# A change to a kernel

A Trainium2 kernel in raw Bass for eight cores. Each change is traced through the code before it is run; then its result is given, and at the end why.

## The inputs

The reference program's inputs, by name, type and shape, before any split over the cores:

~~~text
L0_attn_u: float32 [8, 1024, 512]
L0_attn_in_w: float32 [512, 1536]
L0_attn_in_b: float32 [1536]
L0_attn_short_w: float32 [1536, 3]
L0_attn_short_b: float32 [1536]
L0_attn_mlp_w1: float32 [3, 64]
L0_attn_mlp_b1: float32 [64]
L0_attn_mlp_w2: float32 [64, 64]
L0_attn_mlp_b2: float32 [64]
L0_attn_mlp_w3: float32 [64, 64]
L0_attn_mlp_b3: float32 [64]
L0_attn_mlp_wo: float32 [64, 512]
L0_attn_freq: float32 [1, 64]
L0_attn_filt_bias: float32 [512]
L0_attn_out_w: float32 [512, 512]
L0_attn_out_b: float32 [512]
L0_ffn_router_w: float32 [16, 512]
L0_ffn_router_b: float32 [16]
L0_ffn_w1: float32 [2048, 512]
L0_ffn_b1: float32 [2048]
L0_ffn_w2: float32 [512, 2048]
L0_ffn_b2: float32 [512]
~~~

## The kernel

This version passes the check below. Parts that the changes do not touch are left out, as marked.

~~~python
from contextlib import ExitStack
import numpy as np
import concourse.bass as bass
from concourse import mybir
F32 = mybir.dt.float32
F16 = mybir.dt.float16
ALU = mybir.AluOpType
ACT = mybir.ActivationFunctionType
AX_X = mybir.AxisListType.X
P = 128
NCORES, L, D = 8, 1024, 512
NI, FILT = 3 * D, 64
KD = D // P
NG = D // P
NJ = NI // P
NT = L // P
HF = 512
NCH, NTT = L // HF, HF // P
HID, NE, TOPK = 2048, 16, 4
EPS = 1e-5
NHALF, W = 2, D // 2
GH = NG // NHALF
NPOS = 8
NPAIR = NPOS // 2
FREQ = (0, 2, 4, 6, 1, 3, 5, 7)
# ... lines 26 to 32 stand in the diff
    with ctx:
        def sb(name, offset, shape, dt):
            return nc.alloc_sbuf_tensor_at(name, shape, dt, offset=offset)
        def sem(name):
            return ctx.enter_context(nc.semaphore(name))
        def wait(eng, s, n):
            if n > 0:
                eng.wait_ge(s, n)
        K = 1024
        XS = 384
        XT = XS + 16 * K
        INW = XT + 16 * K
        R56 = INW + 24 * K
        FM = R56 + 24 * K + 64
        IM = FM + 12800
        KH = IM + 12800
        X0 = KH + 34 * K
        KS = X0 + 16 * K
# ... lines 51 to 66 left out
        x0 = sb("x0", X0, [P, NG, L], F32)
# ... lines 68 to 81 left out
        t_m = sb("t_m", IM, [P, 10, W], F32)
        prod_even, prod_odd, prod_1 = ([sb(f"{n}_{k}", at + 4 * K * k, [P, 2, 2, W], F32) for k in range(2)]
                                       for n, at in (("prod_even", VX), ("prod_odd", VX + 8 * K), ("prod_1", X0 + 8 * K)))
        y32 = [sb(f"y32_{i}", KS + 4 * K * i, [P, 2, 2, W], F32) for i in range(2)]
        y_at = (R56, ZHL)
        yh = [sb(f"yh{h}", y_at[h], [P, NPOS, 2, W], F16) for h in range(NHALF)]
        yl = [sb(f"yl{h}", y_at[h] + 8 * K, [P, NPOS, 2, W], F16) for h in range(NHALF)]
        iv = [sb(f"iv{h}", (Z32, KS)[h], [P, NPOS, 2, GH, P], F32) for h in range(NHALF)]
        e_t = sb("e_t", XS, [P, 12, W], F32)
# ... lines 91 to 102 stand in the diff
        ht_lo = [sb(f"ht_lo{m}", X0 + 8 * K * m + 4 * K, [P, KD, HF], F16) for m in range(NCH)]
        NHB = 4
        hid_hi = [sb(f"hid_hi{i}", KS + 2 * K * i, [P, HF], F16) for i in range(NHB)]
        hid_lo = [sb(f"hid_lo{i}", KS + 2 * K * i + K, [P, HF], F16) for i in range(NHB)]
        xn2 = [sb(f"xn2_{i}", KS + 8 * K + 2 * K * i, [P, D], F32) for i in range(2)]
        relu = [sb(f"relu{i}", (KS + 12 * K, XS + 12 * K)[i], [P, HF], F32) for i in range(2)]
        rw_f = sb("rw_f", KS + 14 * K, [P, KD, NE], F32)
# ... lines 110 to 123 stand in the diff
        up_last = [sb(f"up_last{i}", XT + 4 * K * i, [P, L], F32) for i in range(2)]
        assert small <= 224 * K, small
        consts = tables["consts"]
        cuts = np.cumsum((0, P, NJ, 3 * NJ, NJ, 4))
        ident, in_b, short_w, short_b, mlp_v = (consts[:, i:j] for i, j in zip(cuts[:-1], cuts[1:]))
# ... lines 129 to 141 stand in the diff
        inw_in = [sem(f"inw_in{k}") for k in range(KD)]
        eps_d, pad0, tabs = sem("eps_d"), sem("pad0"), sem("tabs")
        st_d, ag_d, sd_d, rs_d, nm_d, xn_d, go = (sem(n) for n in ("st_d", "ag_d", "sd_d", "rs_d", "nm_d", "xn_d", "go"))
        xt_t, xt_h, xt_l = sem("xt_t"), sem("xt_h"), sem("xt_l")
        sw_set = sem("sw_set")
        inw_s, inw_h, inw_l = sem("inw_s"), sem("inw_h"), sem("inw_l")
        f_mm, f_dve, f_sin, k_mm, k_tap, k_fb = (sem(n) for n in ("f_mm", "f_dve", "f_sin", "k_mm", "k_tap", "k_fb"))
        up_mm, up_ev, cv_1, cv_2, vx_p, vx_t, xs_ev = (sem(n) for n in ("up_mm", "up_ev", "cv_1", "cv_2", "vx_p", "vx_t",
                                                                      "xs_ev"))
        bf_d, bf_p = sem("bf_d"), sem("bf_p")
# ... lines 152 to 171 stand in the diff
            return up[s] if s in (2, 3) else up[s % 2]
        def prod(i):
            return prod_1 if i == 1 else (prod_even, prod_odd)[i % 2]
        def up_bank(s):
            return 0 if s == NJ - 1 else 2 + 2 * (s % 2)
# ... lines 177 to 212 stand in the diff
        def tile_at(what, e):
            t, rest = divmod(e - PLAN[what], 2)
            return t if 0 <= t < NTT and not rest else None
        block = ctx.enter_context(nc.Block())
        @block.sync
        def _(sp):
            for t in range(NT):
                sp.dma_start(x_sb[:, t, :], a["x"][t * P:(t + 1) * P, :]).then_inc(x_in[t], 16)
            for k in range(KD):
                sp.dma_start(inw_f[:, k, :], a["in_w"][k * P:(k + 1) * P, :]).then_inc(inw_in[k], 16)
            sp.dma_start(decay[:, :, :], a["decay"].rearrange("(j p) c -> p j c", p=P)).then_inc(decay_in, 16)
            sp.dma_start(fwd_hi[:, :, :], a["fwd_hi"]).then_inc(fwd_in, 16)
# ... lines 225 to 257 stand in the diff
                sp.wait_ge(o_d, (m * NE + NE - 1) * NTT + t + 1)
                sp.dma_start(out[n * P:(n + 1) * P, :], xres[:, n, :]).then_inc(o_st, 16)
            sp.wait_ge(o_st, 16 * NT)
        @block.tensor
        def _(pe):
            mm = nc.tensor.matmul
            def mm3(o, s, m, start, stop):
                mm(o, s[0], m[0], start=start, stop=False)
                mm(o, s[0], m[1], start=False, stop=False)
                return mm(o, s[1], m[0], start=False, stop=stop)
            def filter_layer(n):
                if n:
                    pe.wait_ge(f_sin, n)
                for c in range(2):
                    cs = slice(FILT * c, FILT * (c + 1))
                    if n == 0:
                        last = mm(bank(6)[cs, :], fw1[:, :], zt[:, c * HF:(c + 1) * HF], start=True, stop=True)
                    else:
                        last = mm(bank(6)[cs, :], (fw2, fw3)[n - 1][cs, :], f_h[cs, :], start=True, stop=True)
                last.then_inc(f_mm, 1)
            def transpose_x(t):
# ... lines 279 to 284 left out
                for k in range(KD):
                    last = nc.tensor.transpose(bank(X_BANK[t])[:, k * P:(k + 1) * P], xn[t % 4][:, k * P:(k + 1) * P],
                                               ident[:, :])
                last.then_inc(xt_t, 1)
            def project_part(s, k, halves=range(2)):
                j, b = ORDER[s], up_bank(s)
                js = slice(j * P, (j + 1) * P)
                for c in halves:
                    cs = slice(c * HF, (c + 1) * HF)
                    last = mm3(bank(b + c), (inw_hi[:, k, js], inw_lo[:, k, js]), (xt_hi[:, k, cs], xt_lo[:, k, cs]),
# ... lines 295 to 310 left out
            def transpose_vx(h, r):
# ... lines 312 to 316 left out
                for j in range(4):
                    for g in range(GH):
                        at = pair_bank(r) * HF + j * W + g * P
                        last = nc.tensor.transpose(ps[:, at:at + P],
                                                   vx[:, GH * h + g, (4 * r + j) * P:(4 * r + j + 1) * P], ident[:, :])
                last.then_inc(vx_t, 1)
            def forward(n):
# ... lines 324 to 326 left out
                if n < 2 * NPAIR + 2:
                    wait(pe, k_ev, n - 1)
                else:
                    pe.wait_ge(pt_d, n - 2 * NPAIR - 1)
# ... lines 331 to 340 left out
                for i in range(2):
                    pos = 2 * p + i
                    for ri in range(2):
                        o = bank(pair_bank(n) + i)[:, ri * W:(ri + 1) * W]
                        for src in range(2):
                            at = ((0, 1), (2, 3))[ri][src] if pos == 0 else 1 + 3 * pos + ((0, 1), (1, 2))[ri][src]
                            last = mm3(o, (fwd_hi[:, at, :], fwd_lo[:, at, :]),
                                       (z_hi[:, pos, src, :], z_lo[:, pos, src, :]), src == 0, src == 1)
                last.then_inc(fw_mm, 1)
            def inverse(i):
                h, c, gi = i // 4, i // 2 % 2, i % 2
                pe.wait_ge(y_l, NPAIR * h + 2 * c + 2)
                pe.wait_ge(y_h, NPAIR * h + 2 * c + 2)
                wait(pe, iv_ev, i - 1)
                if i == 0:
                    pe.wait_ge(up_ev, NJ - 1)
                b = 2 + 2 * (i % 2)
                cs = slice(gi * P, (gi + 1) * P)
                for k in range(4):
# ... lines 360 to 366 stand in the diff
                last.then_inc(iv_mm, 1)
            pe.wait_ge(filt_in, 16 * 3)
            filter_layer(0)
# ... lines 370 to 414 left out
            for n in range(3 * NPAIR + 2, 4 * NPAIR):
                forward(n)
            pe.wait_ge(inv_in, 32)
            inverse(0)
            for i in range(1, 5):
                inverse(i)
# ... lines 421 to 435 stand in the diff
                n = m * NTT + t
                pe.wait_ge(xn_2, n + 1)
                if b == B_XT:
                    wait(pe, ht_h, n)
                    wait(pe, ht_l, n)
                    pe.wait_ge(x1_d, NT)
                else:
                    pe.wait_ge(x1_d, t + 1)
                for k in range(KD):
                    last = nc.tensor.transpose(bank(b)[:, k * P:(k + 1) * P], xn2[t % 2][:, k * P:(k + 1) * P],
                                               ident[:, :])
                last.then_inc(ht_t, 1)
            def route(m):
                pe.wait_ge(ht_h, (m + 1) * NTT)
                pe.wait_ge(ht_l, (m + 1) * NTT)
                for t in range(NTT):
                    ts = slice(t * P, (t + 1) * P)
                    for k in range(KD):
                        last = mm3(bank(B_RO[m])[:, t * NE:(t + 1) * NE], (ht_hi[m][:, k, ts], ht_lo[m][:, k, ts]),
                                   (rw_hi[:, k, :], rw_lo[:, k, :]), k == 0, k == KD - 1)
                last.then_inc(ro_mm, 1)
            def mlp_in(n, first=0, end=NTT):
                m, e = divmod(n, NE)
# ... lines 459 to 465 stand in the diff
                    pe.wait_ge(ht_h, m * NTT + end)
                    pe.wait_ge(ht_l, m * NTT + end)
                for k in range(KD):
                    last = mm3(bank(B_HID[n % 3])[:, ts], (w1_hi[:, k, es], w1_lo[:, k, es]),
                               (ht_hi[m][:, k, ts], ht_lo[m][:, k, ts]), k == 0, k == KD - 1)
                if end == NTT:
                    last.then_inc(f1, 1)
            def mlp_out(n):
                e = n % NE
# ... lines 475 to 481 stand in the diff
                i = n % NHB
                for t in range(NTT):
                    ts = slice(t * P, (t + 1) * P)
                    wait(pe, o_d, (n - 1) * NTT + t + 1 if n else 0)
                    mm3(bank(B_ACC + t), (hid_hi[i][:, ts], hid_lo[i][:, ts]), (w2_hi[:, e, :], w2_lo[:, e, :]),
                        True, True).then_inc(f2, 1)
            pe.wait_ge(iv_ev, 2 * NG)
            pe.wait_ge(up_ev, NJ)
# ... lines 490 to 514 stand in the diff
            out_chunk(1, range(NG - 1, NG))
            mlp_in(0, 0, 2)
            for t in range(2, NTT):
# ... lines 518 to 536 left out
        def _(act):
            fn = nc.scalar.activation
# ... lines 539 to 542 left out
            def norm_x(t):
                act.wait_ge(nm_d, t // 4 + 1)
                wait(act, xt_t, t - 3)
                fn(xn[t % 4][:, :], x_sb[:, t, :], ACT.Identity, bias=tables["shift"][:, t:t + 1],
                   scale=tables["rstd"][:, t:t + 1]).then_inc(xn_d, 1)
# ... lines 548 to 557 left out
            def evacuate(s):
                j = ORDER[s]
                src = bank(up_bank(s), 2)
                act.wait_ge(up_mm, s + 1)
                if s < NJ - 1:
                    if s >= 4:
                        act.wait_ge(cv_2, s - 3 if s < 6 else s - 1)
                    fn(up_of(s)[:, :], src, ACT.Identity, bias=in_b[:, j:j + 1], scale=1.0 / SW)
                else:
                    act.wait_ge(up_mm, NJ)
                    for k in range(2):
                        fn(up_last[k][:, :], src, ACT.Identity, bias=tap_bias[k][:, j:j + 1],
                           scale=tap_scale[k][:, j:j + 1])
                g = j % NG
                if j < NG:
                    act.wait_ge(k_tap, NT)
                    if g == NG // 2:
                        act.wait_ge(py_d, 2)
                    acc = x0[:, g, :]
                else:
                    wait(act, vx_p, g - 1)
                    acc = (acc_x1, acc_v)[j // NG - 1][g % 2][:, :]
                fn(acc, src, ACT.Identity, bias=t1_bias[:, j:j + 1], scale=t1_scale[:, j:j + 1]).then_inc(up_ev, 1)
# ... lines 581 to 586 left out
            def split_z(tr, odd):
                act.wait_ge(bf_d, ND * tr + (ND - 3 if odd else ND))
                wait(act, fw_mm, NPAIR * (tr - 1) + 2 + 2 * odd if tr else 0)
                ps_ = slice(4 * odd, 4 * odd + 4)
                fn(z_hi[:, ps_, :, :], z32[:, ps_, :, :], ACT.Copy).then_inc((z_he, z_ho)[odd], 1)
            def take_k(n):
                h, p = divmod(n, NPAIR)
                act.wait_ge(fw_mm, n + 1)
                if n == NPAIR - 1:
                    act.wait_ge(cv_2, 4)
# ... lines 597 to 599 left out
            def split_y(i):
                h, p = divmod(i, NPAIR)
                act.wait_ge(py_d, i + 1)
                if i == 0:
                    act.wait_ge(vx_p, NG)
                if h:
                    act.wait_ge(fw_mm, 3 * NPAIR + p + 1)
                fn(yh[h][:, 2 * p:2 * p + 2, :, :], y32[i % 2][:, :, :, :], ACT.Copy).then_inc(y_h, 1)
            def take_iv(i):
                h, c, gi = i // 4, i // 2 % 2, i % 2
                act.wait_ge(iv_mm, i + 1)
                if h == 0:
                    act.wait_ge(z_le, 4)
                    act.wait_ge(z_lo_, 4)
                else:
# ... lines 615 to 627 stand in the diff
                act.wait_ge(w_in[at], 16 * turn)
                fn(staged(i), staged(i), ACT.Copy, scale=SW).then_inc(w_s, 1)
                act.wait_ge(w_s, i + 1)
                fn(piece_parts(i)[0], staged(i), ACT.Copy).then_inc(w_h, 1)
# ... lines 632 to 635 left out
            act.dma_start(b1[:, :], a["b1"]).then_inc(b1_in, 16)
# ... lines 637 to 657 left out
            act.wait_ge(inw_l, KD)
# ... lines 659 to 690 left out
            evacuate(10)
            split_y(4)
            take_iv(0)
            split_y(5)
            take_iv(1)
            split_y(6)
            take_iv(2)
# ... lines 698 to 715 stand in the diff
                    .then_inc(ht_h, 1)
            def hidden(n):
                act.wait_ge(f1, n + 1)
                wait(act, h_l, n - 1)
                fn(relu[n % 2][:, :], bank(B_HID[n % 3]), ACT.Relu, bias=b1[:, n % NE:n % NE + 1]).then_inc(h_r, 1)
                act.wait_ge(h_r, n + 1)
                wait(act, f2, (n - NHB + 1) * NTT)
                fn(hid_hi[n % NHB][:, :], relu[n % 2][:, :], ACT.Copy).then_inc(h_h, 1)
            act.wait_ge(sm_in, 16 * 3)
            fn(rw_hi[:, :, :], rw_f[:, :, :], ACT.Copy, scale=SW).then_inc(rw_h, 1)
# ... lines 726 to 750 left out
        def _(dve):
            v = nc.vector
            tt, stt = v.tensor_tensor, v.scalar_tensor_tensor
# ... lines 754 to 818 left out
            def butterfly(tr, between=None):
                at = ND * tr
# ... lines 821 to 825 left out
                ends = t_m[:, 6:10, :].rearrange("p (r s) w -> p s r w", r=2)
                at_2, at_6 = FREQ.index(2), FREQ.index(6)
                f73 = slice(FREQ.index(7), FREQ.index(1), -2)
                def done(inst):
                    inst.then_inc(bf_d, 1)
# ... lines 831 to 853 left out
                A, B = t_ab[:, 0:4, :], t_ab[:, 4:8, :]
# ... lines 855 to 869 left out
            def multiply(i):
# ... lines 871 to 882 left out
                for k in range(2):
                    spec = spec_k[:, 2 * p:2 * p + 2, k:k + 1, hs].to_broadcast([P, 2, 2, W])
                    last = tt(prod(i)[k][:, :, :, :], x, spec, ALU.mult)
                    last.then_inc(pt_1, 1)
                dve.wait_ge(pt_1, 2 * i + 2)
                if p == 0:
                    last = tt(prod(i)[0][0:1, 0, 1, :], x[0:1, 0, 1, :], nyq_k[0:1, hs], ALU.mult)
# ... lines 890 to 910 left out
            for j in range(NT):
# ... lines 912 to 928 left out
                if j == 5:
                    dve.wait_ge(tabs, 4)
                    taps_w = short_w.rearrange("p (j k) -> p k j", k=3)
                    for k, shift in enumerate((1, 0)):
                        v.tensor_scalar(tap_scale[k][:, :], taps_w[:, shift, :], 1.0 / SW, None, ALU.mult).then_inc(tabs, 1)
# ... lines 934 to 944 left out
            v.tensor_scalar(b1[:, :], b1[:, :], SW, None, ALU.mult).then_inc(b1_s, 1)
# ... lines 946 to 967 left out
            split_y(5)
            short_conv(10)
            split_y(6)
            def gate(g):
# ... lines 972 to 1051 stand in the diff
            def norm_h(m, t):
                n = m * NTT + t
                wait(dve, ht_t, n - 1)
                v.tensor_scalar(xn2[t % 2][:, :], xres[:, n, :], mv2[:, 2 * n:2 * n + 1], rs2_t[:, n:n + 1],
                                ALU.subtract, ALU.mult).then_inc(xn_2, 1)
# ... lines 1057 to 1061 left out
            def top4(m):
                def by_tile(x):
                    return x[:, :].rearrange("p (t e) -> p t e", t=NTT)
                at = 6 * m
                dve.wait_ge(ro_mm, m + 1)
                stt(lg[:, :], bank(B_RO[m])[:, 0:NTT * NE], 1.0 / SW, rb[:, :], ALU.mult, ALU.add).then_inc(ro_ev, 1)
                dve.wait_ge(ro_ev, m + 1)
                dve.sem_inc(go, 1)
                for t in range(NTT):
                    last = v.max(top8[:, 8 * t:8 * t + 8], lg[:, t * NE:(t + 1) * NE])
                last.then_inc(tk, 1)
                dve.wait_ge(tk, at + 1)
                fourth = top8[:, :].rearrange("p (t e) -> p t e", t=NTT)[:, :, TOPK - 1:TOPK].to_broadcast([P, NTT, NE])
                tt(by_tile(above), by_tile(lg), fourth, ALU.is_gt)
                tt(by_tile(equal), by_tile(lg), fourth, ALU.is_equal).then_inc(tk, 1)
                dve.wait_ge(tk, at + 2)
                v.tensor_reduce(n_above[:, :], by_tile(above), AX_X, ALU.add)
                v.tensor_tensor_scan(rank[:, :], restart[:, :], equal[:, :], 0.0, ALU.mult, ALU.add).then_inc(tk, 1)
                dve.wait_ge(tk, at + 3)
                tt(by_tile(rank), by_tile(rank), n_above[:, :].unsqueeze(2).to_broadcast([P, NTT, NE]), ALU.add) \
                    .then_inc(tk, 1)
                dve.wait_ge(tk, at + 4)
                stt(rank[:, :], rank[:, :], float(TOPK), equal[:, :], ALU.is_le, ALU.mult).then_inc(tk, 1)
                dve.wait_ge(tk, at + 5)
                tt(above[:, :], rank[:, :], above[:, :], ALU.add).then_inc(tk, 1)
                dve.wait_ge(tk, at + 6)
                v.tensor_scalar(pick[m][:, :], above[:, :], 1.0 / (SW * SW), None, ALU.mult).then_inc(pk_d, 1)
# ... lines 1089 to 1091 left out
            def add_block(n):
# ... lines 1093 to 1095 left out
                for t in range(NTT):
                    x1 = xres[:, m * NTT + t, :]
# ... lines 1098 to 1103 left out
            first, second = slice(0, 2), slice(2, NTT)
# ... lines 1105 to 1154 left out
        def _(pool):
            g_ = nc.gpsimd
            tt, stt = g_.tensor_tensor, g_.scalar_tensor_tensor
# ... lines 1158 to 1162 left out
            def butterfly(tr):
                at = NP_ * tr
                x = (ks, ks, xs, xs)[tr][:, tr % 2, :, :]
                A, B = t_ab[:, 0:4, :], t_ab[:, 4:8, :]
                def done(inst):
                    inst.then_inc(bf_p, 1)
# ... lines 1169 to 1174 left out
                wait(pool, bf_d, ND * tr)
                done(tt(A, x[:, 0:4, :], x[:, 4:8, :], ALU.add))
                done(tt(B, x[:, 0:4, :], x[:, 4:8, :], ALU.subtract))
                pool.wait_ge(bf_p, at + 1)
                wait(pool, z_le, tr)
                done(tt(t_c[:, :, :], A[:, 0:2, :], A[:, 2:4, :], ALU.add))
                done(tt(z32[:, FREQ.index(4), :, :], A[:, 0:2, :], A[:, 2:4, :], ALU.subtract))
                pool.wait_ge(bf_p, at + 4)
# ... lines 1183 to 1186 left out
            def last_conv():
                acc = x0[:, NG - 1, :]
                pool.wait_ge(up_ev, NJ)
                tt(acc[:, 1:], acc[:, 1:], up_last[0][:, 0:L - 1], ALU.add).then_inc(cv_1, 1)
                pool.wait_ge(cv_1, NJ)
                tt(acc[:, 2:], acc[:, 2:], up_last[1][:, 0:L - 2], ALU.add).then_inc(cv_2, 1)
            def split_z(tr):
                pool.wait_ge(z_ho, tr + 1)
                wait(pool, fw_mm, NPAIR * tr if tr else 0)
                tt(z_lo[:, 4:8, :, :], z32[:, 4:8, :, :], z_hi[:, 4:8, :, :], ALU.subtract).then_inc(z_lo_, 1)
            def combine(i):
                kr, ki = prod(i)
                pool.wait_ge(pt_d, i + 1)
                if i == 0:
                    pool.wait_ge(bf_d, 3 * ND)
                wait(pool, y_l, i - 1)
# ... lines 1203 to 1237 stand in the diff
                tt(inw_f[:, k, :], inw_f[:, k, :], sw[:, :].to_broadcast([P, NI]), ALU.mult).then_inc(inw_s, 1)
            def split_inw(k):
                pool.wait_ge(inw_h, k + 1)
                tt(inw_lo[:, k, :], inw_f[:, k, :], inw_hi[:, k, :], ALU.subtract).then_inc(inw_l, 1)
            for k in range(KD - 1):
# ... lines 1243 to 1257 left out
            butterfly(3)
            combine(0)
            combine(1)
# ... lines 1261 to 1282 stand in the diff
            split_w(EARLY_W)
            for n in range(NTT):
                add_b2(n)
            for i in range(EARLY_W + 1, READY_W):
                split_w(i)
            for e in range(NE):
                if READY_W + e < NW:
                    split_w(READY_W + e)
# ... lines 1291 to 1294 left out
def layouts(x):
    def cols(v, n):
        return v.reshape(n, P).T
    mlp_v = np.stack([x["L0_attn_mlp_b1"], x["L0_attn_mlp_b2"], x["L0_attn_mlp_b3"],
                      x["L0_attn_freq"].reshape(FILT)], axis=1)
    fw = np.concatenate([x["L0_attn_mlp_w2"], x["L0_attn_mlp_w3"], x["L0_attn_mlp_wo"]], axis=1)
    return {
        "zt_w1": np.concatenate([position_features(), x["L0_attn_mlp_w1"]], axis=1),
        "in_w": x["L0_attn_in_w"],
        "filt_b": x["L0_attn_filt_bias"].reshape(1, D),
        "consts": np.concatenate([np.eye(P, dtype=np.float32), cols(x["L0_attn_in_b"], NJ),
                                  x["L0_attn_short_w"].reshape(NJ, P, 3).transpose(1, 0, 2).reshape(P, 3 * NJ),
# ... lines 1307 to 1313 stand in the diff
        "b1": cols(x["L0_ffn_b1"], NE),
        "w2t": x["L0_ffn_w2"].T,
        "b2": x["L0_ffn_b2"],
# ... lines 1317 to 1320 left out
def transform_matrices():
    q = np.arange(P)
    fwd, inv = [], []
    p = np.arange(P // 2)
    a0 = 2 * np.pi * np.outer(q, 16 * p) / 2048
    a8 = 2 * np.pi * np.outer(q, 8 + 16 * p) / 2048
    none = np.zeros((P, P // 2))
    s0 = -np.sin(a0)
    s0[:, 0] = np.cos(np.pi * q)
    fwd += [np.hstack([np.cos(a0), none]), np.hstack([none, np.cos(a8)]), np.hstack([s0, none]),
            np.hstack([none, -np.sin(a8)])]
# ... lines 1332 to 1344 stand in the diff
    t = np.linspace(0.0, 1.0, L, dtype=f)
    w = (f(2.0 * np.pi) * np.linspace(0.0, L - 1.0, L, dtype=f) / f(L)).astype(f)
    angle = f(0.0001) * w
    return np.stack([t, np.cos(angle), -np.sin(angle)]).astype(f)
def constants():
    f = np.float32
    t = np.linspace(0.0, 1.0, L, dtype=f)
    deltas = np.linspace(np.log(0.01) / 1.5, np.log(0.01) / 0.3, D, dtype=f)
    decay = np.exp(-t[:, None] * np.abs(deltas)[None, :])
    fwd, inv = (parts(m) for m in transform_matrices())
# ... lines 1355 to 1372 left out
~~~

## The check

Each version is built for the chip and then run in the instruction-level simulator with its race detector on. The run must end, and the outputs must be finite and agree with the reference within bounds. A version can fail by a data race, a semaphore race, a deadlock, NaN or inf, wrong values, a read of memory that it has not written, or a refusal by the build. The simulator fills memory that was never written with NaN and refuses most reads of bytes that still belong to an earlier tile. The race detector takes semaphore waits and drains, with what follows from them, as order. Queue order serves between TensorE's matmuls and transposes, except in the row-tile case below; on another engine it does not order a compute instruction's write after an earlier compute instruction's read, whatever the distance. It also counts as data races, when nothing orders them, two engines on one PSUM bank and 32-partition quadrant, reads included; two matmuls from different row tiles of one tiling mode into one bank and quadrant; and two Pool instructions in which different Q7 cores both read or both write the same 16 partitions, the cores being counted from each operand's start partition. A wait on an engine's compute instruction covers its earlier compute instructions. Most reads of SBUF or PSUM bytes last written under another tensor's name are refused, padding included.

## Change 1, to the kernel above

~~~diff
--- before.py
+++ after.py
@@ -26,7 +26,7 @@
 NMAT = 4 + 3 * (NPOS - 1)
 C1, C2, C3 = (float(np.cos(np.pi * k / 8)) for k in (1, 2, 3))
 TAN = C3 / C1
-SW, SK, SV, SY = 64.0, 64.0, 64.0, 64.0
+SW, SK, SV = 64.0, 64.0, 64.0
 ORDER = (8, 4, 9, 5, 10, 6, 11, 7, 0, 1, 2, 3)
 def build(nc, a, out):
     ctx = ExitStack()
@@ -91,12 +91,11 @@
         o_t = sb("o_t", VX, [P, 16, W], F32)
         yconv = sb("yconv", R56 + 8 * K, [P, NT, GH, P], F32)
         g_at = (FM, XT)
-        g_hi = [sb(f"g_hi{h}", g_at[h], [P, GH, L], F16) for h in range(NHALF)]
-        g_lo = [sb(f"g_lo{h}", g_at[h] + 4 * K, [P, GH, L], F16) for h in range(NHALF)]
+        gated = [sb(f"gated{h}", g_at[h], [P, GH, L], F32) for h in range(NHALF)]
         wst = [sb(f"wst{i}", at, [P, 1024], F32) for i, at in enumerate(
-            (XT + 8 * K, XT + 12 * K, FM + 8 * K, IM + 4 * K, KH + 8 * K, KH + 12 * K))]
+            (XT + 8 * K, XT + 12 * K, FM + 8 * K, IM + 4 * K))]
         w1_hi, w1_lo = (sb(n, INW + 16 * K * i, [P, KD, HID], F16) for i, n in enumerate(("w1_hi", "w1_lo")))
-        ow_hi, ow_lo = (sb(n, R56 + 16 * K + 4 * K * i, [P, KD, D], F16) for i, n in enumerate(("ow_hi", "ow_lo")))
+        ow = sb("ow", R56 + 16 * K, [P, KD, D], F32)
         w2_hi, w2_lo = (sb(n, KH + 16 * K * i, [P, NE, D], F16) for i, n in enumerate(("w2_hi", "w2_lo")))
         xres = sb("xres", ZHL, [P, NT, D], F32)
         ht_hi = [sb(f"ht_hi{m}", X0 + 8 * K * m, [P, KD, HF], F16) for m in range(NCH)]
@@ -110,14 +109,15 @@
         rw_hi, rw_lo = (sb(n, KS + 14 * K + 256 + 128 * i, [P, KD, NE], F16) for i, n in enumerate(("rw_hi", "rw_lo")))
         rb = sb("rb", KS + 14 * K + 512, [P, NTT * NE], F32)
         restart = sb("restart", KS + 14 * K + 768, [P, NTT * NE], F32)
-        out_b, b2 = (sb(n, IM + 2 * K * i, [P, D], F32) for i, n in enumerate(("out_b", "b2")))
+        b2 = sb("b2", IM + 2 * K, [P, D], F32)
+        out_b = sb("out_b", IM, [1, D], F32)
         small = END
         tables = {}
         for name, n in (("consts", P + 5 * NJ + 4), ("t1_scale", NJ), ("t1_bias", NJ), ("tap_scale0", NJ),
                         ("tap_bias0", NJ), ("tap_scale1", NJ), ("tap_bias1", NJ), ("stats", NT * 6), ("meanvar", NT * 2), ("std", NT), ("rstd", NT), ("shift", NT),
                         ("newton", NT), ("stats2", NT * 6), ("meanvar2", NT * 2), ("std2", NT), ("rstd2", NT),
                         ("newton2", NT), ("eps", 1), ("sw", 1), ("lg", 64), ("top8", 32), ("above", 64),
-                        ("equal", 64), ("n_above", 4), ("rank", 64), ("pick0", 64), ("pick1", 64), ("b1", NE)):
+                        ("equal", 64), ("n_above", 4), ("rank", 64), ("pick0", 64), ("pick1", 64), ("b1", NE), ("ones", P)):
             tables[name] = sb(name, small, [P, n], F32)
             small += -(-4 * n // 32) * 32
         up = [sb(f"up{i}", (R56 + 16 * K, KH + 24 * K)[i // 2] + 4 * K * (i % 2), [P, L], F32) for i in range(4)]
@@ -129,13 +129,13 @@
         (t1_scale, t1_bias, eps, lg, top8, above, equal, n_above, rank,
          b1) = (tables[n] for n in ("t1_scale", "t1_bias", "eps", "lg", "top8", "above", "equal", "n_above", "rank", "b1"))
         sw = tables["sw"]
+        ones = tables["ones"][0:1, :]
         pick = [tables[f"pick{m}"] for m in range(NCH)]
         tap_scale, tap_bias = ([tables[f"tap_{n}{k}"] for k in range(2)] for n in ("scale", "bias"))
         ps = ctx.enter_context(nc.psum_tensor("ps", [P, 8 * HF], F32))
         def bank(i, n=1):
             return ps[:, i * HF:(i + n) * HF]
-        OW_N, NST = 2, 4
-        NW = OW_N + NE
+        NST, NW = 4, NE
         x_in = [sem(f"x_in{t}") for t in range(NT)]
         const_in, filt_in, decay_in, fwd_in, inv_in = (sem(n) for n in ("const_in", "filt_in", "decay_in", "fwd_in",
                                                                       "inv_in"))
@@ -152,20 +152,20 @@
         z_he, z_ho, z_le, z_lo_ = (sem(n) for n in ("z_he", "z_ho", "z_le", "z_lo_"))
         fw_mm, k_ev, kn_d = sem("fw_mm"), sem("k_ev"), sem("kn_d")
         pt_1, pt_d, py_d, y_h, y_l = (sem(n) for n in ("pt_1", "pt_d", "py_d", "y_h", "y_l"))
-        iv_mm, iv_ev, ib_d, ib_p = (sem(n) for n in ("iv_mm", "iv_ev", "ib_d", "ib_p"))
-        g_d, g_h, g_l = sem("g_d"), sem("g_h"), sem("g_l")
-        w_in = [sem(f"w_in{i}") for i in range(NST + OW_N)]
+        iv_mm, iv_ev, ib_d = (sem(n) for n in ("iv_mm", "iv_ev", "ib_d"))
+        g_d = sem("g_d")
+        w_in = [sem(f"w_in{i}") for i in range(NST)]
+        ow_in, one_set = sem("ow_in"), sem("one_set")
         w_h, w_l = sem("w_h"), sem("w_l")
         b1_in, b1_s, sm_in, rw_h, rw_l, w_s = (sem(n) for n in ("b1_in", "b1_s", "sm_in", "rw_h", "rw_l", "w_s"))
         xr_in = [sem(f"xr_in{t}") for t in range(NT)]
-        ob_in, xr_b, xr_b2 = sem("ob_in"), sem("xr_b"), sem("xr_b2")
+        ob_in, b2_in, xr_b2 = sem("ob_in"), sem("b2_in"), sem("xr_b2")
         op_mm, x1_d, st2, ag2, sd2, rs2, xn_2 = (sem(n) for n in ("op_mm", "x1_d", "st2", "ag2", "sd2", "rs2", "xn_2"))
         ht_t, ht_h, ht_l = sem("ht_t"), sem("ht_h"), sem("ht_l")
         ro_mm, ro_ev, tk, pk_d = (sem(n) for n in ("ro_mm", "ro_ev", "tk", "pk_d"))
         f1, f2, h_r, h_h, h_l, o_d, o_st = (sem(n) for n in ("f1", "f2", "h_r", "h_h", "h_l", "o_d", "o_st"))
         ND, NP_ = 13, 8
-        NDI, NPI = 21, 9
-        ODD_SUMS = (0, 2, 4, 6, 8, 12)
+        NDI = 21
         X_BANK = (0, 1, 2, 3, 0, 1, 7, 6)
         TAP_BANK = X_BANK[4:]
         def up_of(s):
@@ -177,36 +177,29 @@
         def pair_bank(n):
             return (0, 6)[n % 2]
         def piece_parts(i):
-            if i < OW_N:
-                return [w[:, 2 * i:2 * i + 2, :] for w in (ow_hi, ow_lo)]
-            e, second = divmod(i - OW_N, 2)
+            e, second = divmod(i, 2)
             if second:
                 return [w[:, 2 * e:2 * e + 2, :] for w in (w2_hi, w2_lo)]
             return [w[:, :, 2 * e * P:(2 * e + 2) * P] for w in (w1_hi, w1_lo)]
         def piece_source(i):
-            if i < OW_N:
-                return a["out_w"][2 * i * P:(2 * i + 2) * P, :].rearrange("(k p) n -> p k n", p=P)
-            e, second = divmod(i - OW_N, 2)
+            e, second = divmod(i, 2)
             if second:
                 return a["w2t"][2 * e * P:(2 * e + 2) * P, :].rearrange("(e p) n -> p e n", p=P)
             return a["w1t"][:, 2 * e * P:(2 * e + 2) * P].rearrange("(k p) n -> p k n", p=P)
         def place(i):
-            return (NST + i, 1) if i < OW_N else ((i - OW_N) % NST, (i - OW_N) // NST + 1)
+            return i % NST, i // NST + 1
         def staged(i):
-            k = KD if i >= OW_N and (i - OW_N) % 2 == 0 else 2
-            return wst[place(i)[0]][:, :].rearrange("p (k n) -> p k n", k=k)
+            return wst[place(i)[0]][:, :].rearrange("p (k n) -> p k n", k=2 if i % 2 else KD)
         def wait_piece_room(eng, i):
             if i == 0:
-                eng.wait_ge(cv_2, NJ - 1)
-            if i == OW_N:
                 eng.wait_ge(up_mm, NJ)
                 eng.wait_ge(iv_mm, 2 * GH)
-            if i == OW_N + 1:
+            if i == 1:
                 eng.wait_ge(pt_d, NHALF * NPAIR)
         PLAN = dict(norm=2, transpose=3)
         ROUTE_AT, TOP_AT = 11, 11
         NB, AHEAD = NCH * NE, 2
-        EARLY_W = OW_N + 3
+        EARLY_W = 3
         READY_W = EARLY_W + 2
         B_RO, B_XT, B_HID, B_ACC = (7, 2), 2, (0, 1, 3), 4
         OP_BANK, FIRST_XT = (0, 1, 6, 7, 4, 5, 2, 3), (0, 1, 6, 7)
@@ -225,33 +218,32 @@
             sp.dma_start(fwd_lo[:, :, :], a["fwd_lo"]).then_inc(fwd_in, 16)
             def load_piece(i):
                 if i == 0:
-                    sp.wait_ge(pt_d, NPAIR + 2)
-                if i == OW_N:
                     sp.wait_ge(up_mm, NJ)
-                if i == OW_N + 2:
+                if i == 2:
                     sp.wait_ge(fw_mm, 4 * NPAIR)
-                if i == OW_N + 3:
+                if i == 3:
                     sp.wait_ge(iv_mm, 2 * NG)
-                if i >= OW_N + NST:
+                if i >= NST:
                     sp.wait_ge(w_l, i - NST + 1)
                 sp.dma_start(staged(i), piece_source(i)).then_inc(w_in[place(i)[0]], 16)
             sp.wait_ge(bf_d, 4 * ND)
             sp.dma_start(inv_hi[:, :, :], a["inv_hi"]).then_inc(inv_in, 16)
             sp.dma_start(inv_lo[:, :, :], a["inv_lo"]).then_inc(inv_in, 16)
-            for i in range(OW_N + 3):
+            sp.wait_ge(cv_2, NJ - 1)
+            sp.dma_start(ow[:, :, :], a["out_w"].rearrange("(k p) n -> p k n", p=P)).then_inc(ow_in, 16)
+            for i in range(3):
                 load_piece(i)
             sp.wait_ge(iv_mm, 2 * NG)
+            sp.dma_start(out_b[:, :], a["out_b"]).then_inc(ob_in, 16)
             for t in range(NT):
                 sp.dma_start(xres[:, t, :], a["x"][t * P:(t + 1) * P, :]).then_inc(xr_in[t], 16)
-            for dst, name in ((out_b, "out_b"), (b2, "b2")):
-                sp.dma_start(dst[:, :], a[name].partition_broadcast(P)).then_inc(ob_in, 16)
-            load_piece(OW_N + 3)
+            sp.dma_start(b2[:, :], a["b2"].partition_broadcast(P)).then_inc(b2_in, 16)
+            load_piece(3)
             sp.wait_ge(ib_d, 2 * NDI)
-            sp.wait_ge(ib_p, 2 * NPI)
             sp.dma_start(rw_f[:, :, :], a["rwt"].rearrange("(k p) n -> p k n", p=P)).then_inc(sm_in, 16)
             sp.dma_start(rb[:, :], a["rb"].partition_broadcast(P)).then_inc(sm_in, 16)
             sp.dma_start(restart[:, :], a["restart"].partition_broadcast(P)).then_inc(sm_in, 16)
-            for i in range(OW_N + NST, NW):
+            for i in range(NST, NW):
                 load_piece(i)
             for n in range(NT):
                 m, t = divmod(n, NTT)
@@ -360,7 +352,7 @@
                     pos = 4 * c + k
                     o = ps[:, b * HF + k * 2 * P:b * HF + (k + 1) * 2 * P]
                     for src in range(2):
-                        at = 2 * src if pos == 0 else 1 + 3 * pos + 1 - src
+                        at = 2 * src if pos == 0 else 1 + 3 * pos + src
                         last = mm3(o, (yh[h][:, pos, src, cs], yl[h][:, pos, src, cs]),
                                    [v[:, at:at + 2, :].rearrange("p a n -> p (a n)") for v in (inv_hi, inv_lo)],
                                    src == 0, src == 1)
@@ -421,15 +413,11 @@
             project(NJ - 1)
             for i in range(5, 8):
                 inverse(i)
-            def out_high(n, g):
+            def out_bias(n):
+                mm(bank(OP_BANK[n]), ones, out_b[:, :], start=True, stop=False)
+            def out_part(n, g):
                 h, gi = divmod(g, GH)
-                high = g_hi[h][:, gi, n * P:(n + 1) * P]
-                mm(bank(OP_BANK[n]), high, ow_hi[:, g, :], start=g == 0, stop=False)
-                mm(bank(OP_BANK[n]), high, ow_lo[:, g, :], start=False, stop=False)
-            def out_low(n, g):
-                h, gi = divmod(g, GH)
-                last = mm(bank(OP_BANK[n]), g_lo[h][:, gi, n * P:(n + 1) * P], ow_hi[:, g, :],
-                          start=False, stop=g == NG - 1)
+                last = mm(bank(OP_BANK[n]), gated[h][:, gi, n * P:(n + 1) * P], ow[:, g, :], start=False, stop=g == NG - 1)
                 if g == NG - 1:
                     last.then_inc(op_mm, 1)
             def transpose_h(m, t, b):
@@ -459,7 +447,7 @@
                 es, ts = slice(e * P, (e + 1) * P), slice(first * P, end * P)
                 wait(pe, h_r, n - 2)
                 if m == 0 and e % 2 == 0:
-                    pe.wait_ge(w_l, OW_N + e + 1)
+                    pe.wait_ge(w_l, e + 1)
                     if e == 2:
                         pe.wait_ge(x1_d, NT)
                 if n in (0, NE):
@@ -475,7 +463,7 @@
                 pe.wait_ge(h_h, n + 1)
                 pe.wait_ge(h_l, n + 1)
                 if n < NE and e % 2 == 0:
-                    pe.wait_ge(w_l, OW_N + e + 2)
+                    pe.wait_ge(w_l, e + 2)
                 if n == 0:
                     pe.wait_ge(x1_d, NT)
                     pe.wait_ge(ro_ev, 1)
@@ -490,25 +478,25 @@
             pe.wait_ge(pt_d, 2 * NPAIR)
             def out_chunk(m, groups):
                 for g in groups:
-                    pe.wait_ge(w_l, g // GH + 1)
-                    pe.wait_ge(g_h, g + 1)
-                    pe.wait_ge(g_l, g + 1)
+                    pe.wait_ge(g_d, g + 1)
                     for n in range(m * NTT, (m + 1) * NTT):
-                        out_high(n, g)
-                        out_low(n, g)
+                        out_part(n, g)
+            pe.wait_ge(ob_in, 16)
+            pe.wait_ge(one_set, 1)
+            pe.wait_ge(ow_in, 16)
+            for n in range(NTT):
+                out_bias(n)
             out_chunk(0, range(GH))
-            pe.wait_ge(ib_d, 2 * NDI - 8)
+            pe.wait_ge(ib_d, NDI + 8)
+            for n in range(NTT, NT):
+                out_bias(n)
             out_chunk(1, range(GH))
-            pe.wait_ge(w_l, OW_N)
-            pe.wait_ge(g_h, NG - 1)
             for n in range(NTT):
-                out_high(n, NG - 2)
-            pe.wait_ge(g_h, NG)
-            pe.wait_ge(g_l, NG)
+                pe.wait_ge(g_d, NG - 1)
+                out_part(n, NG - 2)
             for n in range(NTT):
-                out_low(n, NG - 2)
-                out_high(n, NG - 1)
-                out_low(n, NG - 1)
+                pe.wait_ge(g_d, NG)
+                out_part(n, NG - 1)
             out_chunk(1, range(GH, NG - 1))
             for t in range(2):
                 transpose_h(0, t, FIRST_XT[t])
@@ -615,13 +603,6 @@
                     act.wait_ge(y_l, 2 * NPAIR)
                 fn(iv[h][:, 4 * c:4 * c + 4, :, gi, :], bank(2 + 2 * (i % 2), 2).rearrange("p (f k q) -> p f k q", f=4, k=2),
                    ACT.Copy).then_inc(iv_ev, 1)
-            def split_g(g):
-                h, gi = divmod(g, GH)
-                act.wait_ge(g_d, g + 1)
-                act.wait_ge(fw_mm, 4 * NPAIR)
-                if h:
-                    act.wait_ge(cv_2, NJ)
-                fn(g_hi[h][:, gi, :].rearrange("p (j q) -> p j q", j=NT), yconv[:, :, gi, :], ACT.Copy).then_inc(g_h, 1)
             def split_w(i):
                 wait_piece_room(act, i)
                 at, turn = place(i)
@@ -698,18 +679,11 @@
             take_iv(3)
             split_y(7)
             take_iv(4)
-            for i in range(OW_N):
+            evacuate(11)
+            for i in range(5, 8):
+                take_iv(i)
+            for i in range(EARLY_W):
                 split_w(i)
-            evacuate(11)
-            for i in range(5, 7):
-                take_iv(i)
-            split_g(0)
-            take_iv(7)
-            split_g(1)
-            for i in range(OW_N, EARLY_W):
-                split_w(i)
-            split_g(2)
-            split_g(3)
             def split_h(m, t, b):
                 act.wait_ge(ht_t, m * NTT + t + 1)
                 fn(ht_hi[m][:, :, t * P:(t + 1) * P], bank(b).rearrange("p (k t) -> p k t", k=KD), ACT.Copy) \
@@ -972,80 +946,74 @@
                 h, gi = divmod(g, GH)
                 dve.wait_ge(ib_d, NDI * (h + 1))
                 dve.wait_ge(cv_2, NJ - NG + g + 1)
-                y = yconv[:, :, gi, :]
-                stt(y, y, SY / L, x0[:, g, :].rearrange("p (j q) -> p j q", j=NT), ALU.mult, ALU.mult).then_inc(g_d, 1)
-            def split_g(g):
-                h, gi = divmod(g, GH)
-                dve.wait_ge(g_h, g + 1)
-                g_parts = [v[h][:, gi, :].rearrange("p (j q) -> p j q", j=NT) for v in (g_lo, g_hi)]
-                tt(g_parts[0], yconv[:, :, gi, :], g_parts[1], ALU.subtract) \
-                    .then_inc(g_l, 1)
+                if g == 0:
+                    dve.wait_ge(fw_mm, 4 * NPAIR)
+                stt(gated[h][:, gi, :].rearrange("p (j q) -> p j q", j=NT), yconv[:, :, gi, :], 1.0 / L,
+                    x0[:, g, :].rearrange("p (j q) -> p j q", j=NT), ALU.mult, ALU.mult).then_inc(g_d, 1)
             def inverse_butterfly(h):
-                at, base = NDI * h, NPI * h
-                x = iv[h][:, :, :, :, :].rearrange("p f k g q -> p f k (g q)")
-                def z(f, ri):
-                    return x[:, FREQ.index(f), ri, :]
+                at = NDI * h
+                x = iv[h][:, :, :, :, :].rearrange("p f k g q -> p (f k) (g q)")
                 def y(j):
                     return yconv[:, j, :, :].rearrange("p j g q -> p j (g q)")
-                def e(n):
-                    return e_t[:, n, :]
-                def o(n):
-                    return o_t[:, n, :]
                 def done(inst):
                     inst.then_inc(ib_d, 1)
-                C_, D_, PV, UQ, W1_, W3_, E0 = 0, 1, 2, 4, 6, 7, 8
-                S17, D17, S35, D35, A, B = ODD_SUMS
-                d17s35, d35s17 = slice(D17, S35 + 2, 3), slice(D35, S17, -5)
+                def after(n):
+                    dve.wait_ge(ib_d, at + n)
+                s2, d2, s2v_d2u, d2v_up = (e_t[:, s, :] for s in (slice(0, 2), slice(2, 4), slice(1, 3), slice(5, 2, -2)))
+                base, near, far, mid = e_t[:, 4:6, :], e_t[:, 6:8, :], e_t[:, 8:10, :], e_t[:, 10:12, :]
+                both = e_t[:, 6:10, :]
+                s_odd, d_odd, turns, ab = (o_t[:, s, :] for s in (slice(0, 4), slice(4, 8), slice(8, 12), slice(0, 4)))
+                u17v17, u35v35, d35_s17, d17_s35 = (o_t[:, s, :] for s in (
+                    slice(0, 6, 5), slice(2, 8, 5), slice(6, 0, -5), slice(4, 2, -1)))
+                sums, diffs, across, ends = (o_t[:, s, :] for s in (
+                    slice(12, 14), slice(14, 16), slice(13, 15), slice(12, 16, 3)))
+                f2, f6 = x[:, 2:4, :], x[:, 6:8, :]
+                f13 = x[:, 8:12, :].rearrange("p (f k) w -> p f (k w)", k=2)
+                f75 = x[:, 12:16, :].rearrange("p (f k) w -> p f (k w)", k=2)[:, ::-1, :]
                 dve.wait_ge(iv_ev, 4 * (h + 1))
                 if h == 0:
                     dve.wait_ge(bf_p, 4 * NP_)
-                done(tt(e(C_), z(0, 0), z(0, 1), ALU.add))
-                done(tt(e(D_), z(0, 0), z(0, 1), ALU.subtract))
-                if h == 0:
+                    dve.wait_ge(py_d, 2 * NPAIR)
                     split_y(2 * NPAIR - 1)
-                else:
-                    split_g(GH * h - 1)
-                done(tt(e(slice(PV, PV + 2)), x[:, FREQ.index(2), :, :], x[:, FREQ.index(6), :, :], ALU.add))
-                done(tt(e(slice(UQ, UQ + 2)), x[:, FREQ.index(2), :, :], x[:, FREQ.index(6), :, :], ALU.subtract))
-                dve.wait_ge(ib_d, at + 4)
-                done(tt(e(slice(E0, E0 + 4, 3)), e(slice(C_, C_ + 2)), x[:, FREQ.index(4), :, :], ALU.add))
-                done(tt(e(slice(E0 + 1, E0 + 3)), e(slice(C_, C_ + 2)), x[:, FREQ.index(4), :, :], ALU.subtract))
-                done(tt(e(W1_), e(UQ), e(PV + 1), ALU.subtract))
-                done(tt(e(W3_), e(UQ), e(PV + 1), ALU.add))
-                dve.wait_ge(ib_p, base + 4)
-                done(stt(o(slice(A + 1, B + 1, 3)), o(d35s17), TAN, o(d17s35), ALU.mult, ALU.add))
-                done(stt(o(slice(A + 3, B + 3, 3)), o(d17s35), -TAN, o(d35s17), ALU.mult, ALU.add))
-                dve.wait_ge(ib_d, at + 8)
-                wait(dve, g_l, GH * h)
-                wait(dve, g_h, GH * h)
-                done(tt(y(slice(0, 7, 6)), e(slice(E0, E0 + 2)), e(slice(PV, UQ + 2, 3)), ALU.add))
-                done(tt(y(slice(4, 1, -2)), e(slice(E0, E0 + 2)), e(slice(PV, UQ + 2, 3)), ALU.subtract))
-                done(stt(y(slice(1, 8, 6)), e(slice(W1_, W1_ + 2)), C2, e(slice(E0 + 2, E0 + 4)), ALU.mult, ALU.add))
-                done(stt(y(slice(5, 2, -2)), e(slice(W1_, W1_ + 2)), -C2, e(slice(E0 + 2, E0 + 4)), ALU.mult, ALU.add))
-                dve.wait_ge(ib_d, at + 10)
-                dve.wait_ge(ib_p, base + NPI - 1)
-                done(tt(o(slice(3, 6)), o(slice(A + 1, A + 4)), o(slice(B, B + 3)), ALU.add))
-                dve.wait_ge(ib_d, at + 15)
-                dve.wait_ge(ib_p, base + NPI)
-                one = [slice(n, n + 1) for n in range(16)]
-                done(tt(y(one[0]), y(one[0]), o(one[A]), ALU.add))
-                done(tt(y(one[4]), y(one[4]), o(one[B + 3]), ALU.subtract))
-                for j, n, c in ((slice(1, 6, 4), slice(0, 3, 2), C1), (slice(3, 8, 4), slice(5, 2, -2), -C1),
-                                (one[2], one[1], C2), (one[6], one[4], -C2)):
-                    done(stt(y(j), o(n), c, y(j), ALU.mult, ALU.add))
+                done(tt(s2, f2, f6, ALU.add))
+                done(tt(d2, f2, f6, ALU.subtract))
+                done(tt(s_odd.rearrange("p (f k) w -> p f (k w)", k=2), f13, f75, ALU.add))
+                done(tt(d_odd.rearrange("p (f k) w -> p f (k w)", k=2), f13, f75, ALU.subtract))
+                done(tt(base[:, 0, :], x[:, 0, :], x[:, 4, :], ALU.add))
+                done(tt(base[:, 1, :], x[:, 0, :], x[:, 4, :], ALU.subtract))
+                after(2)
+                done(stt(near, s2v_d2u, C2, x[:, 5:0:-4, :], ALU.mult, ALU.add))
+                done(stt(far, s2v_d2u, -C2, x[:, 5:0:-4, :], ALU.mult, ALU.add))
+                after(4)
+                done(tt(sums, u17v17, u35v35, ALU.add))
+                done(tt(diffs, u17v17, u35v35, ALU.subtract))
+                done(stt(turns[:, 0:2, :], d35_s17, TAN, d17_s35, ALU.mult, ALU.add))
+                done(stt(turns[:, 2:4, :], d17_s35, -TAN, d35_s17, ALU.mult, ALU.add))
+                wait(dve, g_d, GH * h)
+                done(tt(y(slice(0, 1)), base[:, 0:1, :], s2[:, 0:1, :], ALU.add))
+                done(tt(y(slice(4, 5)), base[:, 0:1, :], s2[:, 0:1, :], ALU.subtract))
+                after(12)
+                done(stt(ab, turns, C1, both, ALU.mult, ALU.add))
+                done(stt(mid, across, C2, d2v_up, ALU.mult, ALU.add))
+                after(14)
+                done(tt(y(slice(0, 5, 4)), y(slice(0, 5, 4)), ends, ALU.add))
+                after(15)
+                done(tt(y(slice(1, 6, 4)), ab[:, 1:4:2, :], ab[:, 0:3:2, :], ALU.add))
+                done(tt(y(slice(7, 2, -4)), ab[:, 1:4:2, :], ab[:, 0:3:2, :], ALU.subtract))
+                after(16)
+                done(tt(y(slice(2, 3)), mid[:, 0:1, :], mid[:, 1:2, :], ALU.add))
+                done(tt(y(slice(6, 7)), mid[:, 0:1, :], mid[:, 1:2, :], ALU.subtract))
             for h in range(NHALF):
                 inverse_butterfly(h)
                 for g in range(GH * h, GH * h + GH):
                     gate(g)
-                for g in range(GH * h, GH * h + GH if h else GH - 1):
-                    split_g(g)
             st2_t, mv2, sd2_t, rs2_t, nw2 = (tables[n] for n in ("stats2", "meanvar2", "std2", "rstd2", "newton2"))
             def residual(m, t, b):
                 n = m * NTT + t
                 x1 = xres[:, n, :]
                 dve.wait_ge(op_mm, n + 1)
-                dve.wait_ge(xr_b, n + 1)
-                stt(x1, bank(b), 1.0 / (SY * SW), x1, ALU.mult, ALU.add).then_inc(x1_d, 1)
+                dve.wait_ge(xr_in[n], 16)
+                tt(x1, bank(b), x1, ALU.add).then_inc(x1_d, 1)
             def stats_h(n):
                 dve.wait_ge(x1_d, n + 1)
                 v.bn_stats(st2_t[:, 6 * n:6 * n + 6], xres[:, n, :]).then_inc(st2, 1)
@@ -1203,35 +1171,12 @@
                 y = y32[i % 2]
                 tt(y[:, :, 0, :], kr[:, :, 0, :], ki[:, :, 1, :], ALU.subtract)
                 tt(y[:, :, 1, :], kr[:, :, 1, :], ki[:, :, 0, :], ALU.add).then_inc(py_d, 1)
-            def odd_inverse(h):
-                at = NPI * h
-                x = iv[h][:, :, :, :, :].rearrange("p f k g q -> p f k (g q)")
-                S17, D17, S35, D35, A, B = ODD_SUMS
-                def o(n):
-                    return o_t[:, n, :]
-                def done(inst):
-                    inst.then_inc(ib_p, 1)
-                pool.wait_ge(iv_ev, 4 * (h + 1))
-                if h:
-                    pool.wait_ge(ib_d, NDI * h)
-                f1_, f3_, f5_, f7_ = (x[:, FREQ.index(f), :, :] for f in (1, 3, 5, 7))
-                done(tt(o_t[:, S17:S17 + 2, :], f1_, f7_, ALU.add))
-                done(tt(o_t[:, D17:D17 + 2, :], f1_, f7_, ALU.subtract))
-                done(tt(o_t[:, S35:S35 + 2, :], f3_, f5_, ALU.add))
-                done(tt(o_t[:, D35:D35 + 2, :], f3_, f5_, ALU.subtract))
-                pool.wait_ge(ib_p, at + 4)
-                done(tt(o(A), o(S17), o(S35), ALU.add))
-                done(tt(o(A + 2), o(S17), o(S35), ALU.subtract))
-                done(tt(o(B + 1), o(D17 + 1), o(D35 + 1), ALU.add))
-                done(tt(o(B + 3), o(D17 + 1), o(D35 + 1), ALU.subtract))
-                pool.wait_ge(ib_p, at + NPI - 1)
-                pool.wait_ge(ib_d, NDI * h + 10)
-                done(tt(o(slice(0, 3)), o(slice(A + 1, A + 4)), o(slice(B, B + 3)), ALU.subtract))
             def split_w(i):
                 pool.wait_ge(w_h, i + 1)
                 hi, lo = piece_parts(i)
                 tt(lo, staged(i), hi, ALU.subtract).then_inc(w_l, 1)
             g_.memset(sw[:, :], SW).then_inc(sw_set, 1)
+            g_.memset(ones, 1.0).then_inc(one_set, 1)
             pool.wait_ge(sw_set, 1)
             def scale_inw(k):
                 pool.wait_ge(inw_in[k], 16)
@@ -1261,22 +1206,10 @@
             split_z(3)
             for i in range(2, 2 * NPAIR):
                 combine(i)
-            odd_inverse(0)
-            split_w(0)
             last_conv()
-            odd_inverse(1)
-            for i in range(1, OW_N):
+            for i in range(EARLY_W):
                 split_w(i)
-            def add_out_b(n):
-                pool.wait_ge(xr_in[n], 16)
-                tt(xres[:, n, :], xres[:, n, :], out_b[:, :], ALU.add).then_inc(xr_b, 1)
-            pool.wait_ge(ob_in, 32)
-            for n in range(NTT):
-                add_out_b(n)
-            for i in range(OW_N, EARLY_W):
-                split_w(i)
-            for n in range(NTT, NT):
-                add_out_b(n)
+            pool.wait_ge(b2_in, 16)
             def add_b2(n):
                 pool.wait_ge(xn_2, n + 1)
                 tt(xres[:, n, :], xres[:, n, :], b2[:, :], ALU.add).then_inc(xr_b2, 1)
@@ -1307,7 +1240,7 @@
                                   cols(x["L0_attn_short_b"], NJ), np.concatenate([mlp_v, mlp_v])], axis=1),
         "fw": np.concatenate([fw, fw]),
         "out_w": x["L0_attn_out_w"],
-        "out_b": x["L0_attn_out_b"],
+        "out_b": x["L0_attn_out_b"].reshape(1, D),
         "rwt": x["L0_ffn_router_w"].T,
         "rb": np.concatenate([x["L0_ffn_router_b"]] * NTT),
         "w1t": x["L0_ffn_w1"].T,
@@ -1332,13 +1265,13 @@
     c0, n0 = np.cos(a0).T.copy(), -np.sin(a0).T
     c0[0] *= 0.5
     n0[0] = 0.5 * np.cos(np.pi * q)
-    none = none.T
-    inv += [np.vstack([c0, none]), np.vstack([none, np.cos(a8).T]), np.vstack([n0, none]), np.vstack([none, -np.sin(a8).T])]
+    c8, n8 = np.cos(a8).T, -np.sin(a8).T
+    inv += [np.vstack([c0, c8]), np.vstack([c0, -c8]), np.vstack([n0, n8]), np.vstack([n0, -n8])]
     for f in FREQ[1:]:
         ang = 2 * np.pi * np.outer(q, f + 16 * np.arange(P)) / 2048
         c, s = np.cos(ang), np.sin(ang)
         fwd += [c, -s, -c]
-        inv += [-s.T, c.T, s.T]
+        inv += [c.T, -s.T, -c.T]
     return [np.stack(m, axis=1) for m in (fwd, inv)]
 def position_features():
     f = np.float32
~~~

### Trace

1. The diff, hunk by hunk.
 - `SY` goes.
 - `g_hi/g_lo` (F16) become `gated[h]`, F32 `[P, GH, L]`, 8 KiB at FM and XT. `wst` drops from six slots to four. `ow_hi/ow_lo` become `ow`, F32, 8 KiB at R56+16K. `out_b` becomes `[1, D]` at IM, and a `ones` table is added.
 - Semaphores `ib_p`, `g_h`, `g_l`, `xr_b` go; `ow_in`, `one_set`, `b2_in` come. `NDI` stays 21.
 - Weight pieces are renumbered without `OW_N`.
 - SP loads `ow` after `cv_2`, and `out_b`, `b2` separately.
 - PE `inverse` uses `src` order with new inverse matrices. `out_high/out_low` become `out_bias/out_part`.
 - ACT loses `split_g`, and `evacuate(11)` comes before `split_w`.
 - DVE: `gate` writes `gated`; `inverse_butterfly` is rewritten; `residual` is a plain add.
 - Pool loses `odd_inverse` and `add_out_b`.
 - `layouts` and the inverse matrices change.

2. Space. `gated[0]` is GH*L*4 = 2*1024*4 = 8192 bytes at FM, so `wst[2]` at FM+8K is clear. `gated[1]` covers XT to XT+8K, and `wst[0]` starts at XT+8K. The old hi and lo halves took the same 8 KiB. `ow` is 4*512*4 = 8 KiB, as the two F16 halves were. `ones` adds 512 bytes; the total against 224 KiB rests partly on unprinted constants, and the growth is small.

3. Weight pieces. `place(i)` is `i % 4, i // 4 + 1`: piece 0 gives slot 0 turn 1, piece 3 slot 3, piece 4 slot 0 turn 2, piece 15 slot 3 turn 4. `load_piece(4)` waits `w_l` 1, which is the release of piece 0. `mlp_in` at e=2 waits `w_l` 3, which is piece 2, the w1 piece for experts 2 and 3. `mlp_out` at e=2 waits 4, which is piece 3. The numbering agrees.

4. Count in `inverse_butterfly`. Increments: s2, d2, s_odd, d_odd, base0, base1 = 6; near, far = 8; sums, diffs = 10; two turns = 12; y0, y4 = 14; ab, mid = 16; y(0,4) = 17; y(1,5) = 18; y(7,3) = 19; y2 and y6 = 21. This equals `NDI`.

5. Index slices. `x` rows in FREQ order: f0 at 0,1; f2 at 2,3; f4 at 4,5; f6 at 6,7; f1 at 8,9; f3 at 10,11; f5 at 12,13; f7 at 14,15. `f75` reverses 12..15 to f7, f5, matching f1, f3. `u17v17` is slots 0,5; `u35v35` 2,7; `d35_s17` 6,1; `d17_s35` 4,3. `slice(5, 2, -2)` is base[1], d2[1]. `ab` overwrites slots 0..3 after `after(12)`, so the reads by ops 9 to 12 are closed.

6. Does every read in that function follow a wait on its writer? near and far read ops 1 and 2: `after(2)`. sums to turns read ops 3 and 4: `after(4)`. Op 13, `tt(y(slice(0, 1)), base[:, 0:1, :], s2[:, 0:1, :], ALU.add)`, reads base[0], written by op 5. The last `ib_d` wait before it is `after(4)`, value at+4; `wait(dve, g_d, GH * h)` is skipped for h=0 and for h=1 concerns the earlier half. No semaphore wait covers op 5. Eight ops lie between; the Trainium skill reports that one intervening VectorE op removed the stale reads it measured, so the silicon may well be right, but the detector takes waits and drains as order. This stays a possible data race.

7. The `gated[1]` region. Who else uses XT to XT+8K late? `up_last[i]` is at `XT + 4 * K * i`, `[P, L]` F32: bytes 0..4K and 4K..8K. `gated[1][:, 0, :]` is exactly the bytes of `up_last[0]`, and `gated[1][:, 1, :]` those of `up_last[1]`. `up_last` is written by ACT in `evacuate(11)` and read by Pool in `last_conv`: `tt(acc[:, 1:], acc[:, 1:], up_last[0][:, 0:L - 1], ALU.add).then_inc(cv_1, 1)`, then the `up_last[1]` add with `cv_2`.

8. Does the writer of `gated[1]` wait for those reads? The removed ACT `split_g` held `if h: act.wait_ge(cv_2, NJ)`, value 12. The new writer is `gate(g)` on DVE: `dve.wait_ge(cv_2, NJ - NG + g + 1)`. For g=2 this is 12-4+2+1 = 11; for g=3 it is 12. Eleven is met by the convolutions ahead of the last, and `last_conv` supplies the twelfth only after its second add. So gate(2) can write `up_last[0]`'s bytes before Pool's first add reads them. gate(3), which waits 12, is closed.

9. Is there another path from Pool's read to gate(2)? `dve.wait_ge(ib_d, NDI * 2)` is DVE's own count. `inverse_butterfly(1)` waits `iv_ev` 8 and `g_d` 2; its `bf_p` and `py_d` waits are for h=0 and lie before `last_conv` in Pool order, since Pool runs `combine(7)` and then `last_conv()`. `iv_ev` 8 comes from ACT's `take_iv(7)`, after `evacuate(11)`, which orders the write of `up_last`, not Pool's read. PE's `inverse` waits `y_l`, `y_h`, `iv_ev`, and for i=0 `up_ev`; none carries the twelfth `cv_2`. The old `odd_inverse(1)`, queued on Pool after `last_conv`, once tied DVE to Pool through `ib_p`; it is gone. The write is therefore unordered with the read, on different engines, and the same holds for the read under another tensor's name should DVE arrive first.

10. Remaining places, briefly. `gated[0]` at FM: gate(0) waits `fw_mm` 16, all forward matmuls. `out_b` loads after `iv_mm` 8, while `t_m` at IM was last used by butterflies that precede the spectra. `ones` is memset by Pool, and PE waits `one_set`. `out_part` waits `g_d` g+1, and `out_bias` starts each bank with K=1. Chunk 1's biases wait `ib_d` NDI+8 = 29, past half 1's start, so `iv_ev` 8 has released banks 2 to 5. `x[5:0:-4]` reads `iv`, ordered by `iv_ev`.

11. Forecast. The arithmetic and piece numbering hold. The lost `cv_2` 12 wait leaves DVE's gate(2) write of XT..XT+4K unordered with Pool's read of `up_last[0]`; with no ordering path this is expected to be reported as a data race whatever the timing. The uncovered read of `base` is a second candidate of the same kind and comes slightly earlier.

Verdict before the run: it fails with a data race (chance of passing: 4 in 100).

### Result

The version failed with a data race.

~~~text
RaceCondition: Single-core race (core 0)
READ(e_t_95) without proper synchronization with prior op WRITE(e_t_95) which is DVE instruction #187, but this READ is only synchronized with DVE instructions through #186.
Prior Instruction I-3460 : DVE TensorTensor out=[dt.float32@e_t_95_set+1024:[[3072, 128], [1, 256]]] in=[dt.float32@iv0_93_set:[[4096, 128], [1, 256]], dt.float32@iv0_93_set+1024:[[4096, 128], [1, 256]]] op=AluOpType.add  update:S[ib_d]++1
Current Instruction I-3470 : DVE TensorTensor out=[dt.float32@yconv_97_set:[[2048, 128], [1, 256]]] in=[dt.float32@e_t_95_set+1024:[[3072, 128], [1, 256]], dt.float32@e_t_95_set:[[3072, 128], [1, 256]]] op=AluOpType.add  update:S[ib_d]++1
~~~

## Trying a fix

Step 6 found the reported fault: I-3470 is op 13, reading `base[0]` at e_t+1024; I-3460, DVE #187, is op 5, while `after(4)` covers only #186. `after(5)` must precede op 13. Steps 8 and 9 name the other slip: gate(2) waits `cv_2` 11 and needs 12.

~~~diff
--- before.py
+++ after.py
@@ -946,5 +946,5 @@
                 h, gi = divmod(g, GH)
                 dve.wait_ge(ib_d, NDI * (h + 1))
-                dve.wait_ge(cv_2, NJ - NG + g + 1)
+                dve.wait_ge(cv_2, NJ if h else NJ - NG + g + 1)
                 if g == 0:
                     dve.wait_ge(fw_mm, 4 * NPAIR)
@@ -990,4 +990,5 @@
                 done(stt(turns[:, 0:2, :], d35_s17, TAN, d17_s35, ALU.mult, ALU.add))
                 done(stt(turns[:, 2:4, :], d17_s35, -TAN, d35_s17, ALU.mult, ALU.add))
+                after(5)
                 wait(dve, g_d, GH * h)
                 done(tt(y(slice(0, 1)), base[:, 0:1, :], s2[:, 0:1, :], ALU.add))
~~~

The new wait covers op 5 for both y(0) and y(4); later readers of `base[1]` are covered by `after(12)`. Both gates of half 1 now wait for Pool's last read of `up_last`. No count or space changes. No deadlock arises: `last_conv` needs `up_ev` 12, and `iv_ev` 8, already awaited by half 1, comes after `evacuate(11)`. The remaining risk is a hidden fault in left-out lines or in the K=1 bias matmuls. Chance of passing: 86 in 100.

The patched version passed the check.

The run confirms that the patched version passes the check; it was not run on a chip. `after(5)` cures the fault for the check. Raising `after(4)` to 5 would serve too. The `cv_2` hunk was not tested alone, so its need is not proven by a run. It gives up the overlap of gate(2) with `last_conv`; gate(3) already waited for 12. The change's aim is kept.

## Why change 1 failed

The check's rule decides: waits and drains, with what follows from them, make order, and VectorE queue order does not. Before the change, `dve.wait_ge(ib_d, at + 8)` stood ahead of the first `y` operations and covered the `e_t` values they read.

The Trainium skill's VectorE page measured one intervening operation removing stale reads, though it says that the vendor's compiler treats a same-engine read after a write as needing a semaphore.

For gate(2) the rule is that a write over bytes another engine reads must wait for that read; ACT's `split_g` once held `cv_2` at `NJ`. No run shows that race by itself.

On a chip. Only the checker objects to this; by the code and the pages no harm to the result on a chip follows (not run).

The trace in hindsight. The outcome was right, but its leading cause was not the pair reported. Step 6 found that pair; step 11 ranked it second. Step 6 is false where it says "Eight ops lie between": operations 6 to 12 are seven. The gate(2) finding of steps 7 to 9 stands on the printed lines; the result does not test it, and the patched version no longer has it. Steps 8 and 10 rest partly on left-out lines, for the earlier convolutions and `t_m`.

To carry over. When a change moves work onto one engine and restructures its counted waits, list for each read the increment number of its writer and compare it with the last wait on that semaphore before the read, since this check does not let VectorE queue order stand in. Where one wait replaces another engine's, confirm its count for every iteration, as with 11 against 12 here.
